# A change to a kernel

A Trainium2 kernel in raw Bass. Each change is traced through the code before it is run; then its result is given, and at the end why.

## The inputs

From the reference program:

~~~python
kernel_name = 'mk_conv_preact_d2_conv_nchw256_b1e158'
_drawn_inputs = setup_inputs
def setup_inputs(seed: int = 0):
    np.random.seed(seed)
    _w = jnp.asarray
    def _rec_inputs():
        import jax
        import jax.numpy as jnp
        _gk = jax.random.key(seed)
        x = -0.000125 + 0.9999 * jax.random.normal(jax.random.fold_in(_gk, 1), (8, 256, 128, 128), jnp.float32)
        return x
    x = _rec_inputs()
    def _L0_conv_setup():
        import jax, jax.numpy as jnp
        import numpy as np
        HEADS = 4
        DIM_HEAD = 32
        EPS = 1e-05
        key = jax.random.key(seed)
        ks = jax.random.split(key, 4)
        B, dim, H, W = (8, 256, 128, 128)
        hidden = HEADS * DIM_HEAD
        x = jax.random.normal(ks[0], (B, dim, H, W), dtype=jnp.float32)
        qkv_w = jax.random.normal(ks[1], (3 * hidden, dim), dtype=jnp.float32) * (1.0 / np.sqrt(dim))
        conv_w = jax.random.normal(ks[2], (dim, hidden), dtype=jnp.float32) * (1.0 / np.sqrt(hidden))
        conv_b = jax.random.normal(ks[3], (dim,), dtype=jnp.float32) * 0.01
        gamma = jnp.ones((dim,), dtype=jnp.float32)
        beta = jnp.zeros((dim,), dtype=jnp.float32)
        return {'x': x, 'qkv_w': qkv_w, 'conv_w': conv_w, 'conv_b': conv_b, 'gamma': gamma, 'beta': beta}
    _L0_conv_all = _L0_conv_setup()
    _L0_conv_in = {k: v for k, v in _L0_conv_all.items() if k in ('qkv_w', 'conv_w', 'conv_b', 'gamma', 'beta', )}
    del _L0_conv_all
    def _L1_conv_setup():
        import jax, jax.numpy as jnp
        import numpy as np
        key = jax.random.key(seed)
        k1, k2, k3, k4 = jax.random.split(key, 4)
        B, C, O, H, W = (32, 256, 256, 56, 56)
        HID = max(C // 16, 8)
        x = jax.random.normal(k1, (B, C, H, W), dtype=jnp.float32)
        w_conv = jax.random.normal(k2, (O, C, 1, 1), dtype=jnp.float32) / np.sqrt(C)
        w_se1 = jax.random.normal(k3, (HID, C), dtype=jnp.float32) / np.sqrt(C)
        w_se_out = jax.random.normal(k4, (O * C, HID), dtype=jnp.float32) / np.sqrt(HID)
        return {'x': x, 'w_conv': w_conv, 'w_se1': w_se1, 'w_se_out': w_se_out}
    _L1_conv_all = _L1_conv_setup()
    _L1_conv_in = {k: v for k, v in _L1_conv_all.items() if k in ('w_conv', 'w_se1', 'w_se_out', )}
    del _L1_conv_all
    return {
        "x": x,
        "L0_conv_qkv_w": _L0_conv_in["qkv_w"],
        "L0_conv_conv_w": _L0_conv_in["conv_w"],
        "L0_conv_conv_b": _L0_conv_in["conv_b"],
        "L0_conv_gamma": _L0_conv_in["gamma"],
        "L0_conv_beta": _L0_conv_in["beta"],
        "L1_conv_w_conv": _L1_conv_in["w_conv"],
        "L1_conv_w_se1": _L1_conv_in["w_se1"],
        "L1_conv_w_se_out": _L1_conv_in["w_se_out"],
    }
def setup_inputs(seed=0):
    import zlib
    import numpy as np
    out = dict(_drawn_inputs(seed))
    spreads = {'L0_conv_gamma': (1.0, 0.6), 'L0_conv_beta': (0.0, 0.1)}
    factors = {'L0_conv_qkv_w': 8.0, 'L0_conv_conv_w': 8.0, 'L0_conv_conv_b': 8.0}
    for name, (base, spread) in spreads.items():
        noise = np.random.default_rng([zlib.crc32(name.encode()), seed]).standard_normal(out[name].shape)
        drawn = base * np.exp(spread * noise) if base else spread * noise
        out[name] = jnp.asarray(drawn.astype(out[name].dtype))
    for name, factor in factors.items():
        out[name] = (out[name] * factor).astype(out[name].dtype)
    return out
~~~

## The kernel

This version passes the check below.

~~~python
import concourse.bass as bass
from concourse import mybir
from contextlib import ExitStack
F32 = mybir.dt.float32
F32R = mybir.dt.float32r
ALU = mybir.AluOpType
ACT = mybir.ActivationFunctionType
AXX = mybir.AxisListType.X
P = 128
HEADS, DH = 4, 32
HID = HEADS * DH
GC = 8
T = 512
NT = T // P
EPS = 1e-5
BIG = 3.0e38
def block_program(nc, x, qkv_w, conv_w, conv_b, gamma, beta, w_conv, w_se1, w_se_out, out):
    B, C, H, W = x.shape
    N = H * W
    NH = C // P
    NCH = N // T
    NPR = NCH // 2
    NQ = NPR // 4
    J = w_se1.shape[0]
    G1 = HID + 1
    x_v = x.rearrange("b (h p) r w -> b p h (r w)", p=P)
    out_v = out.rearrange("b (h p) r w -> b p h (r w)", p=P)
    q_dram = nc.dram_tensor("q_dram", (B, P, N), F32, kind="Internal").ap()
    se_dram = nc.dram_tensor("se_dram", (NH, P, C * J), F32, kind="Internal").ap()
    ctx = ExitStack()
    with ctx:
        def sb(name, shape, dtype=F32):
            return ctx.enter_context(nc.sbuf_tensor(name, shape, dtype))
        def sem(name):
            return ctx.enter_context(nc.semaphore(name))
        x_sb = sb("x_sb", [P, NH, N])
        ident = sb("ident", [P, P])
        ones = sb("ones", [P, P])
        group = sb("group", [P, P])
        headmask = sb("headmask", [P, P])
        powers = sb("powers", [P, NH])
        wqvk = sb("wqvk", [P, 2, NH, 3 * HID], F32R)
        convT = sb("convT", [P, C])
        w1T = sb("w1T", [P, NH, C])
        se1T = sb("se1T", [P, NH, J])
        vecs = sb("vecs", [P, 3, NH])
        work = sb("work", [P, 8 * T])
        e_k = work[:, 0:2 * T].rearrange("p (u n) -> p u n", u=2)
        q_sb = work[:, 2 * T:4 * T].rearrange("p (u a d) -> p u a d", u=2, d=DH)
        qT = work[:, 4 * T:6 * T].rearrange("p (u n) -> p u n", u=2)
        e_kT = work[:, 6 * T:7 * T].rearrange("p (t c) -> p t c", t=NT)
        xn = sb("xn", [P, NH, T])
        xhl = sb("xhl", [P, 2, 2, NH, T], F32R)
        v_sb = sb("v_sb", [P, 2, NT, G1])
        qn = sb("qn", [P, 2, NT, G1])
        qm = sb("qm", [P, NT * HEADS])
        qsum = sb("qsum", [P, NT * HEADS])
        qinv = sb("qinv", [P, 2, NT * HEADS])
        negk = sb("negk", [P, 1])
        negmax = sb("negmax", [P, 2])
        alpha = sb("alpha", [P, 2])
        acc = sb("acc", [P, G1])
        gram = sb("gram", [P, G1])
        bn = sb("bn", [P, NH, NCH, 6])
        mv = sb("mv", [P, NH, 2])
        sm = sb("sm", [P, 24, NH])
        MT = sb("MT", [P, C])
        ctxm = sb("ctxm", [P, P])
        gs = sb("gs", [P, G1])
        pz = sb("pz", [P, C])
        hid = sb("hid", [P, 4, J])
        sq = sb("sq", [P, NH, NCH])
        WB = sb("WB", [P, NH, C])
        WS = sb("WS", [P, 2, NH, C], F32R)
        ql = sb("ql", [P, 2, 2 * T])
        (DEV, SVAR, RR, NB, DELTA, D2, VB, RS, A, TT, CC, SQS, AD, MEAN1, VAR1, DEV1, S1, R1, POOL,
         VEC, DD) = (sm[:, n, :] for n in range(21))
        se_sb = [xhl[:, :, :, :, :].rearrange("p u s h n -> p (u s h n)").bitcast(F32), work[:, :]]
        pooled = pz[:, :].rearrange("p (h c) -> p h c", h=NH)
        wq_raw = work[:, 0:3 * C].rearrange("p (t c) -> p t c", t=3)
        cw_raw = work[:, 3 * C:4 * C].rearrange("p (t c) -> p t c", t=NH)
        w1_raw = work[:, 4 * C:6 * C].rearrange("p (t c) -> p t c", t=NH)
        PS = ctx.enter_context(nc.psum_tensor("PS", [P, 8, T], F32))
        ps_k = PS[:, 0, :]
        ps_qv = [PS[:, 1 + 2 * u:3 + 2 * u, :].rearrange("p a (b c) -> p (a b) c", c=2 * HID)
                 for u in range(2)]
        ps_eT, ps_qT, ps_cg = PS[:, 5, :], PS[:, 6, :], PS[:, 7, :]
        ring = [PS[:, 1 + n, :] for n in range(4)]
        w_in = [sem(f"w_in{n}") for n in range(4)]
        se_out = [sem(f"se_out{n}") for n in range(NH)]
        se_in = [sem(f"se_in{n}") for n in range(NH)]
        pool_step, consts = sem("pool_step"), sem("consts")
        w_tr, w_cp = sem("w_tr"), sem("w_cp")
        x_in = [sem(f"x_in{n}") for n in range(4)]
        out_st = [sem(f"out_st{n}") for n in range(4)]
        q_st = [sem(f"q_st{n}") for n in range(2)]
        q_in = [sem(f"q_in{n}") for n in range(2)]
        sp_passed = sem("sp_passed")
        xh_ready, xl_ready = sem("xh_ready"), sem("xl_ready")
        xn_ready, k_ready, qv_ready = sem("xn_ready"), sem("k_ready"), sem("qv_ready")
        negmax_ready, ek_ready, alpha_ready = sem("negmax_ready"), sem("ek_ready"), sem("alpha_ready")
        q_shift, q_exp, q_inv, qn_ready = sem("q_shift"), sem("q_exp"), sem("q_inv"), sem("qn_ready")
        v_ready, eT_ps, eT_sb = sem("v_ready"), sem("eT_ps"), sem("eT_sb")
        qT_ps, qT_sb, cg_ready, cg_used = sem("qT_ps"), sem("qT_sb"), sem("cg_ready"), sem("cg_used")
        x1h_ready, x1l_ready = sem("x1h_ready"), sem("x1l_ready")
        ring_full, ring_used, sq_done = sem("ring_full"), sem("ring_used"), sem("sq_done")
        s0 = [sem(f"s0_{n}") for n in range(6)]
        s1 = [sem(f"s1_{n}") for n in range(8)]
        s2 = [sem(f"s2_{n}") for n in range(12)]
        block = ctx.enter_context(nc.Block())
        PARTS = ((0, 0), (0, 1), (1, 0))
        RING = 2 * 2 * NCH
        @block.sync
        def _(sp):
            sp.dma_start(wq_raw, qkv_w.rearrange("(t p) c -> p t c", p=P)).then_inc(w_in[0], 16)
            sp.dma_start(cw_raw, conv_w.rearrange("(t p) c -> p t c", p=P)).then_inc(w_in[1], 16)
            sp.dma_start(w1_raw, w_conv.rearrange("(t p) c i j -> p t (c i j)", p=P)).then_inc(w_in[2], 16)
            def load_pair(b, i, u):
                sp.dma_start(x_sb[:, :, bass.ds(i * (8 * T) + u * (2 * T), 2 * T)],
                             x_v[b, :, :, bass.ds(i * (8 * T) + u * (2 * T), 2 * T)]).then_inc(x_in[u], 16)
            with sp.Fori(0, NQ) as i:
                for u in range(4):
                    sp.wait_ge(x_in[u], i * 16)
                    load_pair(0, i, u)
            with nc.allow_non_contiguous_dma("vectors and the squeeze weights, once"):
                for n, v in enumerate((conv_b, gamma, beta)):
                    sp.dma_start(vecs[:, n, :], v.rearrange("(h p) -> p h", p=P)).then_inc(w_in[3], 16)
                    sp.wait_ge(w_in[3], 16 * (n + 1))
                for h in range(NH):
                    sp.dma_start(se1T[:, h, :], w_se1[:, h * P:(h + 1) * P].rearrange("j p -> p j")).then_inc(w_in[3], 16)
                    sp.wait_ge(w_in[3], 16 * (h + 4))
                for h in range(NH):
                    sp.dma_start(se_dram[h].rearrange("p (o j) -> p o j", j=J),
                                 w_se_out.rearrange("(o h p) j -> h p o j", h=NH, p=P)[h]).then_inc(se_out[h], 16)
            def store_pair(b, i, u):
                sp.wait_ge(ring_used, b * RING + i * 16 + (2 * NCH + 4 * (u + 1)) + 3)
                sp.sem_inc(sp_passed, 1)
                sp.wait_ge(out_st[u], b * (NQ * 16) + i * 16)
                sp.sem_inc(sp_passed, 1)
                sp.dma_start(out_v[b, :, :, bass.ds(i * (8 * T) + u * (2 * T), 2 * T)],
                             x_sb[:, :, bass.ds(i * (8 * T) + u * (2 * T), 2 * T)]).then_inc(out_st[u], 16)
            def load_next(b, i, u):
                sp.wait_ge(out_st[u], b * (NQ * 16) + (i + 1) * 16)
                sp.sem_inc(sp_passed, 1)
                sp.wait_ge(x_in[u], b * (NQ * 16) + (i + NQ) * 16)
                sp.sem_inc(sp_passed, 1)
                load_pair(b + 1, i, u)
            def image(b, last):
                with sp.Fori(0, NPR) as i:
                    for u in range(2):
                        sp.wait_ge(qT_sb, b * NCH + i * 2 + u + 1)
                        sp.dma_start(q_dram[b, :, bass.ds(i * (2 * T) + u * T, T)], qT[:, u, :]).then_inc(q_st[u], 16)
                def load_queries(i, u):
                    sp.wait_ge(ring_full, b * RING + i * 8 + u * 4)
                    sp.sem_inc(sp_passed, 1)
                    sp.dma_start(ql[:, u, :], q_dram[b, :, bass.ds(i * (4 * T) + u * (2 * T), 2 * T)])\
                      .then_inc(q_in[u], 16)
                for u in range(2):
                    sp.wait_ge(q_st[u], (b + 1) * (NPR * 16))
                sp.sem_inc(sp_passed, 1)
                for u in range(2):
                    load_queries(0, u)
                sp.wait_ge(s1[0], b + 1)
                sp.sem_inc(sp_passed, 1)
                for h in range(NH):
                    sp.wait_ge(se_out[h], 16)
                    sp.dma_start(se_sb[h], se_dram[h]).then_inc(se_in[h], 16)
                with sp.Fori(1, NPR // 2) as i:
                    for u in range(2):
                        load_queries(i, u)
                if last:
                    with sp.Fori(0, NQ) as i:
                        for u in range(4):
                            store_pair(b, i, u)
                    return
                for u in range(4):
                    store_pair(b, 0, u)
                    if u >= 2:
                        load_next(b, 0, u - 2)
                with sp.Fori(0, NQ - 1) as i:
                    for u in range(4):
                        store_pair(b, i + 1, u)
                        load_next(b, i + (u // 2), (u + 2) % 4)
                for u in range(2, 4):
                    load_next(b, NQ - 1, u)
            with sp.Fori(0, B - 1) as b:
                image(b, False)
            image(B - 1, True)
            for u in range(4):
                sp.wait_ge(out_st[u], B * NQ * 16)
        @block.gpsimd
        def _(pool):
            steps = [0]
            def step(ins):
                steps[0] += 1
                ins.then_inc(pool_step, 1)
                pool.wait_ge(pool_step, steps[0])
            step(nc.gpsimd.memset(ident[:, :], 0.0))
            step(nc.gpsimd.affine_select(out=ident[:, :], in_=ident[:, :], compare_op=ALU.not_equal, fill=1.0,
                                         base=0, pattern=[[-1, P]], channel_multiplier=1))
            step(nc.gpsimd.memset(ones[:, :], 1.0))
            step(nc.gpsimd.memset(powers[:, :], -0.5))
            step(nc.gpsimd.memset(v_sb[:, :, :, HID:G1], 1.0))
            step(nc.gpsimd.memset(qn[:, :, :, HID:G1], 1.0))
            for tile, size, value in ((group, GC, 1.0 / GC), (headmask, DH, float(DH) ** -0.5 / N)):
                step(nc.gpsimd.memset(tile[:, :], value))
                v = tile[:, :].rearrange("p (g s) -> p g s", s=size)
                step(nc.gpsimd.affine_select(out=v, in_=v, compare_op=ALU.is_ge, fill=0.0, base=0,
                                             pattern=[[-size, P // size], [0, size]], channel_multiplier=1))
                step(nc.gpsimd.affine_select(out=v, in_=v, compare_op=ALU.is_ge, fill=0.0, base=size - 1,
                                             pattern=[[size, P // size], [0, size]], channel_multiplier=-1))
            pool.sem_inc(consts, 1)
            with pool.Fori(0, B) as b:
                pool.wait_ge(s0[4], b + 1)
                nc.gpsimd.tensor_tensor(RR, S1, powers[:, :], ALU.pow).then_inc(s0[5], 1)
                c0 = b * NCH
                def low(g, u):
                    pool.wait_ge(xh_ready, g + 1)
                    nc.gpsimd.tensor_tensor(xhl[:, u, 1, :, :], xn[:, :, :], xhl[:, u, 0, :, :].bitcast(F32),
                                            ALU.subtract).then_inc(xl_ready, 1)
                def queries(g, u):
                    pool.wait_ge(q_inv, g + 1)
                    pool.wait_ge(cg_ready, g)
                    nc.gpsimd.tensor_tensor(
                        qn[:, u, :, 0:HID].rearrange("p t (e d) -> p t e d", d=DH),
                        q_sb[:, u, :, :].rearrange("p (t e) d -> p t e d", e=HEADS),
                        qinv[:, u, :].rearrange("p (t e) -> p t e", e=HEADS)[:, :, :, None]
                        .to_broadcast([P, NT, HEADS, DH]), ALU.mult).then_inc(qn_ready, 1)
                low(c0, 0)
                with pool.Fori(0, NPR - 1) as i:
                    low(c0 + i * 2 + 1, 1)
                    queries(c0 + i * 2, 0)
                    low(c0 + i * 2 + 2, 0)
                    queries(c0 + i * 2 + 1, 1)
                low(c0 + (NCH - 1), 1)
                queries(c0 + (NCH - 2), 0)
                queries(c0 + (NCH - 1), 1)
                pool.wait_ge(s1[6], b + 1)
                nc.gpsimd.tensor_tensor(RS, VB, powers[:, :], ALU.pow).then_inc(s1[7], 1)
                pool.wait_ge(s2[4], b + 1)
                nc.gpsimd.tensor_tensor(R1, S1, powers[:, :], ALU.pow).then_inc(s2[5], 1)
                with pool.Fori(0, NPR) as i:
                    for u in range(2):
                        pool.wait_ge(x1h_ready, c0 + i * 2 + u + 1)
                        nc.gpsimd.tensor_tensor(xhl[:, u, 1, :, :], x_sb[:, :, bass.ds(i * (2 * T) + u * T, T)],
                                                xhl[:, u, 0, :, :].bitcast(F32), ALU.subtract).then_inc(x1l_ready, 1)
        @block.scalar
        def _(act):
            def high(g, u):
                act.wait_ge(xn_ready, g + 1)
                act.wait_ge(qv_ready, g)
                nc.scalar.activation(xhl[:, u, 0, :, :], xn[:, :, :], ACT.Copy).then_inc(xh_ready, 1)
            def exp_k(b, g, u):
                act.wait_ge(negmax_ready, g + 1)
                act.wait_ge(eT_ps, g)
                nc.scalar.activation(e_k[:, u, :], ps_k, ACT.Exp, bias=negmax[:, u:u + 1]).then_inc(ek_ready, 1)
                act.wait_ge(cg_used, g)
                nc.scalar.activation(alpha[:, u:u + 1], negmax[:, 1 - u:2 - u], ACT.Exp, scale=-1.0,
                                     bias=negmax[:, u:u + 1]).then_inc(alpha_ready, 1)
            def copy_v(g, u):
                act.wait_ge(q_shift, g + 2)
                act.wait_ge(cg_ready, g)
                nc.scalar.activation(v_sb[:, u, :, 0:HID], ps_qv[u][:, :, HID:2 * HID], ACT.Copy).then_inc(v_ready, 1)
            def exp_q(g, u):
                act.wait_ge(q_shift, g + 2)
                nc.scalar.activation(q_sb[:, u, :, :], q_sb[:, u, :, :], ACT.Exp).then_inc(q_exp, 1)
            def copy_eT(g, u):
                act.wait_ge(eT_ps, g + 2)
                act.wait_ge(cg_ready, g + 1)
                nc.scalar.activation(e_kT[:, :, :], ps_eT.rearrange("p (t c) -> p t c", t=NT), ACT.Copy)\
                  .then_inc(eT_sb, 1)
            def copy_qT(g, u, spilled):
                act.wait_ge(qT_ps, g + 1)
                act.wait_ge(q_st[u], spilled)
                nc.scalar.activation(qT[:, u, :], ps_qT, ACT.Copy).then_inc(qT_sb, 1)
            def image(b):
                c0 = b * NCH
                high(c0, 0)
                high(c0 + 1, 1)
                exp_k(b, c0, 0)
                copy_v(c0, 0)
                exp_q(c0, 0)
                def step(g, u, spilled, more=True):
                    if more:
                        high(g + 1, 1 - u)
                    exp_k(b, g, u)
                    copy_eT(g - 1, 1 - u)
                    copy_v(g, u)
                    copy_qT(g - 1, 1 - u, spilled)
                    exp_q(g, u)
                st0 = b * (NPR * 16)
                with act.Fori(0, NPR - 1) as i:
                    step(c0 + i * 2 + 1, 1, st0 + i * 16)
                    step(c0 + i * 2 + 2, 0, st0 + i * 16)
                step(c0 + (NCH - 1), 1, st0 + (NPR - 1) * 16, False)
                copy_eT(c0 + (NCH - 1), 1)
                copy_qT(c0 + (NCH - 1), 1, st0 + (NPR - 1) * 16)
                act.wait_ge(s1[6], b + 1)
                with act.Fori(0, NPR) as i:
                    for u in range(2):
                        for h in range(NH):
                            n = i * 4 + 2 * u + h
                            act.wait_ge(ring_used, b * RING + n + 4)
                            act.wait_ge(sq_done, b * (2 * NCH) + n)
                            nc.scalar.activation(ps_k, x_sb[:, h, bass.ds(i * (2 * T) + u * T, T)],
                                                 ACT.Square, bias=NB[:, h:h + 1],
                                                 accum_out=sq[:, h, bass.ds(i * 2 + u, 1)]).then_inc(sq_done, 1)
                act.wait_ge(s2[7], b + 1)
                nc.scalar.activation(hid[:, 0, :], ps_qT[:, 8:8 + J], ACT.Exp, scale=-1.0).then_inc(s2[8], 1)
                with act.Fori(0, NPR) as i:
                    for u in range(2):
                        if u == 0:
                            act.wait_ge(s2[9], b + 1)
                        act.wait_ge(ring_full, b * RING + (2 * NCH) + i * 4 + 2 * u + 2)
                        nc.scalar.activation(xhl[:, u, 0, :, :], x_sb[:, :, bass.ds(i * (2 * T) + u * T, T)],
                                             ACT.Copy).then_inc(x1h_ready, 1)
            with act.Fori(0, B) as b:
                image(b)
        @block.tensor
        def _(pe):
            mm = nc.tensor.matmul
            pe.wait_ge(consts, 1)
            for n in range(3):
                pe.wait_ge(w_in[n], 16)
            tr = 0
            for raw_w, blocks in ((wq_raw, 3), (cw_raw, 1), (w1_raw, 2)):
                for h in range(NH):
                    if raw_w is cw_raw:
                        srcs = [cw_raw[:, h, :]]
                    else:
                        srcs = [raw_w[:, t, h * P:(h + 1) * P] for t in range(blocks)]
                    if tr >= 2:
                        pe.wait_ge(w_cp, tr - 1)
                    for t, s in enumerate(srcs):
                        last = nc.tensor.transpose(PS[:, tr % 2, t * P:(t + 1) * P], s, ident[:, :])
                    last.then_inc(w_tr, 1)
                    tr += 1
            pe.wait_ge(w_cp, 6)
            pe.sem_inc(cg_ready, 1)
            pe.sem_inc(eT_ps, 1)
            pe.sem_inc(ring_full, 4)
            def products(g, u):
                pe.wait_ge(xl_ready, g + 1)
                pe.wait_ge(ek_ready, g)
                n = 0
                for h in range(NH):
                    for a, b in PARTS:
                        last = mm(ps_k, wqvk[:, a, h, 2 * HID:3 * HID], xhl[:, u, b, h, :],
                                  start=(n == 0), stop=(n == len(PARTS) * NH - 1))
                        n += 1
                last.then_inc(k_ready, 1)
                pe.wait_ge(v_ready, g)
                for t in range(NT):
                    n = 0
                    for h in range(NH):
                        for a, b in PARTS:
                            last = mm(ps_qv[u][:, t, :], xhl[:, u, a, h, t * P:(t + 1) * P], wqvk[:, b, h, 0:2 * HID],
                                      start=(n == 0), stop=(n == len(PARTS) * NH - 1))
                            n += 1
                last.then_inc(qv_ready, 1)
            def contexts(g, u):
                pe.wait_ge(ek_ready, g + 1)
                pe.wait_ge(eT_sb, g)
                for t in range(NT):
                    last = nc.tensor.transpose(ps_eT[:, t * P:(t + 1) * P], e_k[:, u, t * P:(t + 1) * P], ident[:, :])
                last.then_inc(eT_ps, 1)
                pe.wait_ge(qn_ready, g + 2)
                pe.wait_ge(qT_sb, g)
                for t in range(NT):
                    last = nc.tensor.transpose(ps_qT[:, t * P:(t + 1) * P], qn[:, u, t, 0:HID], ident[:, :])
                last.then_inc(qT_ps, 1)
                pe.wait_ge(cg_used, g + 1)
                for t in range(NT):
                    mm(ps_cg[:, G1:2 * G1], qn[:, u, t, 0:HID], qn[:, u, t, :], start=(t == 0), stop=(t == NT - 1))
                pe.wait_ge(eT_sb, g + 1)
                pe.wait_ge(v_ready, g + 2)
                for t in range(NT):
                    last = mm(ps_cg[:, 0:G1], e_kT[:, t, :], v_sb[:, u, t, :], start=(t == 0), stop=(t == NT - 1))
                last.then_inc(cg_ready, 1)
            with pe.Fori(0, B) as b:
                pe.wait_ge(s0[0], b + 1)
                mm(ps_cg[:, 0:NH], group[:, :], mv[:, :, 0], start=True, stop=True).then_inc(s0[1], 1)
                pe.wait_ge(s0[2], b + 1)
                mm(ps_cg[:, 8:8 + NH], group[:, :], SVAR, start=True, stop=True).then_inc(s0[3], 1)
                c0 = b * NCH
                products(c0, 0)
                with pe.Fori(0, NPR - 1) as i:
                    products(c0 + i * 2 + 1, 1)
                    contexts(c0 + i * 2, 0)
                    products(c0 + i * 2 + 2, 0)
                    contexts(c0 + i * 2 + 1, 1)
                products(c0 + (NCH - 1), 1)
                contexts(c0 + (NCH - 2), 0)
                contexts(c0 + (NCH - 1), 1)
                pe.wait_ge(s1[0], b + 1)
                pe.wait_ge(qT_sb, c0 + NCH)
                mm(ps_qT[:, 0:C], ctxm[:, :], convT[:, :], start=True, stop=True).then_inc(s1[1], 1)
                pe.wait_ge(s1[2], b + 1)
                mm(ps_eT[:, 0:C], gs[:, 0:HID], MT[:, :], start=True, stop=True)
                for h in range(NH):
                    last = mm(ps_qT[:, C + h:C + h + 1], MT[:, h * P:(h + 1) * P], gs[:, HID:G1], start=True, stop=True)
                last.then_inc(s1[3], 1)
                pe.wait_ge(s1[4], b + 1)
                for h in range(NH):
                    last = mm(ps_qT[:, C + 4 + h:C + 5 + h], pz[:, h * P:(h + 1) * P], ones[:, 0:1], start=True, stop=True)
                last.then_inc(s1[5], 1)
                with pe.Fori(0, NPR // 2) as i:
                    for v in range(2):
                        pe.wait_ge(q_in[v], b * (NPR * 8) + i * 16 + 16)
                        for u in range(2):
                            for h in range(NH):
                                n = 2 * u + h
                                pe.wait_ge(ring_used, b * RING + i * 8 + 4 * v + n)
                                mm(ring[n], MT[:, h * P:(h + 1) * P], ql[:, v, u * T:(u + 1) * T],
                                   start=True, stop=True).then_inc(ring_full, 1)
                pe.wait_ge(s2[0], b + 1)
                mm(ps_cg[:, 0:NH], group[:, :], MEAN1, start=True, stop=True).then_inc(s2[1], 1)
                pe.wait_ge(s2[2], b + 1)
                mm(ps_cg[:, 8:8 + NH], group[:, :], SVAR, start=True, stop=True).then_inc(s2[3], 1)
                pe.wait_ge(s2[6], b + 1)
                for h in range(NH):
                    last = mm(ps_qT[:, 8:8 + J], pooled[:, h, :], se1T[:, h, :], start=(h == 0), stop=(h == NH - 1))
                last.then_inc(s2[7], 1)
                pe.wait_ge(s2[9], b + 1)
                for o in range(NH):
                    for h in range(NH):
                        last = mm(ps_cg[:, 16 + o:17 + o], WB[:, h, o * P:(o + 1) * P], VEC[:, h:h + 1],
                                  start=(h == 0), stop=(h == NH - 1))
                last.then_inc(s2[10], 1)
                with pe.Fori(0, NPR) as i:
                    for u in range(2):
                        pe.wait_ge(x1l_ready, c0 + i * 2 + u + 1)
                        for o in range(NH):
                            n = 2 * u + o
                            pe.wait_ge(ring_used, b * RING + (2 * NCH) + i * 4 + n)
                            m = 0
                            for h in range(NH):
                                for a, c in PARTS:
                                    last = mm(ring[n], WS[:, a, h, o * P:(o + 1) * P], xhl[:, u, c, h, :],
                                              start=(m == 0), stop=(m == len(PARTS) * NH - 1))
                                    m += 1
                            last.then_inc(ring_full, 1)
        @block.vector
        def _(dve):
            v_ = nc.vector
            tr = 0
            for dst in (wqvk[:, :, 0, :], wqvk[:, :, 1, :], convT[:, 0:P], convT[:, P:C], w1T[:, 0, :], w1T[:, 1, :]):
                dve.wait_ge(w_tr, tr + 1)
                if tr < 2:
                    for t, c in ((0, 0), (1, 2), (2, 1)):
                        v_.tensor_copy(dst[:, 0, c * HID:(c + 1) * HID], PS[:, tr % 2, t * P:(t + 1) * P])
                    dve.drain()
                    for t, c in ((0, 0), (1, 2), (2, 1)):
                        last = v_.tensor_tensor(dst[:, 1, c * HID:(c + 1) * HID], PS[:, tr % 2, t * P:(t + 1) * P],
                                                dst[:, 0, c * HID:(c + 1) * HID].bitcast(F32), ALU.subtract)
                else:
                    last = v_.tensor_copy(dst, PS[:, tr % 2, 0:dst.shape[1]])
                last.then_inc(w_cp, 1)
                tr += 1
            dve.drain()
            for s, n in ((v_ready, 1), (q_shift, 1), (ring_used, 3), (cg_used, 1)):
                dve.sem_inc(s, n)
            dve.wait_ge(consts, 1)
            dve.wait_ge(w_in[3], 80)
            def stats(b, i, u):
                dve.wait_ge(x_in[u], b * (NQ * 16) + i * 16 + 16)
                for k in range(2):
                    for h in range(NH):
                        v_.bn_stats(bn[:, h, bass.ds(i * 8 + (2 * u + k), 1), :].rearrange("p a s -> p (a s)"),
                                    x_sb[:, h, bass.ds(i * (8 * T) + (2 * u + k) * T, T)])
            def normalise(g, c, u):
                dve.wait_ge(xl_ready, g)
                for h in range(NH):
                    last = v_.tensor_scalar(xn[:, h, :], x_sb[:, h, bass.ds(c, T)], RR[:, h:h + 1],
                                            TT[:, h:h + 1], ALU.mult, ALU.add)
                last.then_inc(xn_ready, 1)
            def maxima(g, u):
                dve.wait_ge(k_ready, g + 1)
                v_.tensor_reduce(negk[:, :], ps_k, axis=AXX, op=ALU.max, negate=True)
                dve.drain()
                dve.wait_ge(alpha_ready, g)
                v_.tensor_tensor(negmax[:, u:u + 1], negmax[:, 1 - u:2 - u], negk[:, :], ALU.min)\
                    .then_inc(negmax_ready, 1)
                dve.wait_ge(qv_ready, g + 2)
                q4 = ps_qv[u][:, :, 0:HID].rearrange("p t (e d) -> p t e d", d=DH)
                qm4 = qm[:, :].rearrange("p (t e) -> p t e", e=HEADS)
                v_.tensor_reduce(qm4, q4, axis=AXX, op=ALU.max)
                dve.drain()
                dve.wait_ge(qn_ready, g)
                v_.tensor_tensor(q_sb[:, u, :, :].rearrange("p (t e) d -> p t e d", e=HEADS), q4,
                                 qm4[:, :, :, None].to_broadcast([P, NT, HEADS, DH]), ALU.subtract)\
                    .then_inc(q_shift, 1)
            def accumulate(g, u):
                dve.wait_ge(cg_ready, g + 2)
                dve.wait_ge(alpha_ready, g + 1)
                v_.scalar_tensor_tensor(acc[:, :], acc[:, :], alpha[:, u:u + 1], ps_cg[:, 0:G1], ALU.mult, ALU.add)
                v_.tensor_tensor(gram[:, :], gram[:, :], ps_cg[:, G1:2 * G1], ALU.add).then_inc(cg_used, 1)
            def sums(g, u):
                dve.wait_ge(q_exp, g + 1)
                v_.tensor_reduce(qsum[:, :], q_sb[:, u, :, :], axis=AXX, op=ALU.add)
                dve.drain()
                v_.reciprocal(qinv[:, u, :], qsum[:, :]).then_inc(q_inv, 1)
            dve.sem_inc(qn_ready, 1)
            dve.sem_inc(qv_ready, 1)
            def final(b, i, u):
                for k in range(2):
                    for h in range(NH):
                        dve.wait_ge(ring_full, b * RING + i * 16 + (2 * NCH + 4 * u + 2 * k + h + 1) + 4)
                        xc = x_sb[:, h, bass.ds(i * (8 * T) + (2 * u + k) * T, T)]
                        v_.scalar_tensor_tensor(xc, ring[2 * k + h], DD[:, h:h + 1], xc, ALU.add, ALU.add)\
                            .then_inc(ring_used, 1)
            def image(b, last):
                c0 = b * NCH
                for u in range(4):
                    stats(b, NQ - 1, u)
                v_.memset(acc[:, :], 0.0)
                v_.memset(gram[:, :], 0.0)
                v_.memset(negmax[:, 1:2], BIG)
                dve.drain()
                for h in range(NH):
                    ins = v_.bn_aggr(mv[:, h, :], bn[:, h, :, :].rearrange("p c s -> p (c s)"))
                ins.then_inc(s0[0], 1)
                dve.drain()
                v_.tensor_scalar(NB, mv[:, :, 0], -1.0, None, ALU.mult)
                dve.wait_ge(s0[1], b + 1)
                v_.tensor_tensor(DEV, mv[:, :, 0], ps_cg[:, 0:NH], ALU.subtract)
                dve.drain()
                v_.tensor_tensor(D2, DEV, DEV, ALU.mult)
                dve.drain()
                v_.tensor_tensor(SVAR, mv[:, :, 1], D2, ALU.add).then_inc(s0[2], 1)
                dve.wait_ge(s0[3], b + 1)
                v_.tensor_scalar(S1, ps_cg[:, 8:8 + NH], EPS, None, ALU.add).then_inc(s0[4], 1)
                v_.tensor_copy(TT, ps_cg[:, 0:NH])
                dve.drain()
                dve.wait_ge(s0[5], b + 1)
                v_.scalar_tensor_tensor(TT, TT, -1.0, RR, ALU.mult, ALU.mult)
                dve.drain()
                normalise(c0, 0, 0)
                normalise(c0 + 1, T, 1)
                maxima(c0, 0)
                sums(c0, 0)
                with dve.Fori(0, NPR - 1) as i:
                    g = c0 + i * 2
                    normalise(g + 2, i * (2 * T) + 2 * T, 0)
                    maxima(g + 1, 1)
                    accumulate(g, 0)
                    sums(g + 1, 1)
                    normalise(g + 3, i * (2 * T) + 3 * T, 1)
                    maxima(g + 2, 0)
                    accumulate(g + 1, 1)
                    sums(g + 2, 0)
                maxima(c0 + (NCH - 1), 1)
                accumulate(c0 + (NCH - 2), 0)
                sums(c0 + (NCH - 1), 1)
                dve.drain()
                accumulate(c0 + (NCH - 1), 1)
                dve.drain()
                v_.reciprocal(DEV[:, 0:1], acc[:, HID:G1])
                v_.tensor_scalar(gs[:, :], gram[:, :], 1.0 / N, None, ALU.mult)
                dve.drain()
                v_.scalar_tensor_tensor(ctxm[:, :], acc[:, 0:HID], DEV[:, 0:1], headmask[:, :], ALU.mult, ALU.mult)\
                    .then_inc(s1[0], 1)
                dve.wait_ge(s1[1], b + 1)
                v_.tensor_copy(MT[:, :], ps_qT[:, 0:C]).then_inc(s1[2], 1)
                dve.wait_ge(s1[3], b + 1)
                v_.tensor_copy(DELTA, ps_qT[:, C:C + NH])
                dve.drain()
                v_.tensor_tensor(pz[:, :], MT[:, :], ps_eT[:, 0:C], ALU.mult).then_inc(s1[4], 1)
                v_.tensor_tensor(D2, DELTA, DELTA, ALU.mult)
                dve.drain()
                dve.wait_ge(s1[5], b + 1)
                v_.tensor_tensor(VAR1, ps_qT[:, C + 4:C + 4 + NH], D2, ALU.subtract)
                dve.drain()
                v_.tensor_scalar(VB, VAR1, 0.0, EPS, ALU.max, ALU.add).then_inc(s1[6], 1)
                v_.tensor_tensor(TT, vecs[:, 0, :], DELTA, ALU.add)
                dve.wait_ge(s1[7], b + 1)
                v_.tensor_tensor(A, RS, vecs[:, 1, :], ALU.mult)
                dve.drain()
                v_.tensor_tensor(TT, vecs[:, 0, :], TT, ALU.subtract)
                v_.tensor_tensor(AD, A, DELTA, ALU.mult)
                dve.drain()
                v_.tensor_tensor(CC, TT, A, ALU.mult)
                v_.tensor_tensor(MEAN1, mv[:, :, 0], AD, ALU.add)
                dve.drain()
                v_.tensor_tensor(CC, CC, vecs[:, 2, :], ALU.add)
                dve.drain()
                v_.tensor_tensor(MEAN1, MEAN1, CC, ALU.add)
                v_.tensor_tensor(D2, AD, AD, ALU.mult)
                with dve.Fori(0, NPR) as i:
                    for u in range(2):
                        for h in range(NH):
                            n = 2 * u + h
                            dve.wait_ge(ring_full, b * RING + i * 4 + n + 5)
                            xc = x_sb[:, h, bass.ds(i * (2 * T) + u * T, T)]
                            v_.scalar_tensor_tensor(xc, ring[n], A[:, h:h + 1], xc, ALU.mult, ALU.add)\
                                .then_inc(ring_used, 1)
                dve.drain()
                dve.wait_ge(s1[6], b + 1)
                ins = v_.tensor_copy(TT, MEAN1)
                ins.then_inc(s2[0], 1)
                dve.wait_ge(sq_done, (b + 1) * (2 * NCH))
                v_.tensor_reduce(SQS, sq[:, :, :], axis=AXX, op=ALU.add)
                dve.drain()
                v_.scalar_tensor_tensor(VAR1, SQS, 1.0 / N, D2, ALU.mult, ALU.subtract)
                dve.wait_ge(s2[1], b + 1)
                v_.tensor_tensor(DEV1, MEAN1, ps_cg[:, 0:NH], ALU.subtract)
                v_.tensor_tensor(VEC, CC, ps_cg[:, 0:NH], ALU.subtract)
                dve.drain()
                v_.tensor_tensor(D2, DEV1, DEV1, ALU.mult)
                dve.drain()
                v_.tensor_tensor(SVAR, VAR1, D2, ALU.add).then_inc(s2[2], 1)
                dve.wait_ge(s2[3], b + 1)
                v_.tensor_scalar(S1, ps_cg[:, 8:8 + NH], EPS, None, ALU.add).then_inc(s2[4], 1)
                dve.wait_ge(s2[5], b + 1)
                v_.tensor_tensor(POOL, DEV1, R1, ALU.mult)
                v_.tensor_tensor(VEC, VEC, R1, ALU.mult)
                dve.drain()
                for h in range(NH):
                    ins = v_.tensor_scalar(pooled[:, h, :], ones[:, :], POOL[:, h:h + 1], None, ALU.mult)
                ins.then_inc(s2[6], 1)
                dve.wait_ge(s2[8], b + 1)
                v_.tensor_scalar(hid[:, 1, :], hid[:, 0, :], 1.0, None, ALU.add)
                dve.drain()
                v_.reciprocal(hid[:, 2, :], hid[:, 1, :])
                dve.drain()
                v_.tensor_tensor(hid[:, 3, :], ps_qT[:, 8:8 + J], hid[:, 2, :], ALU.mult)
                dve.drain()
                for h in range(NH):
                    dve.wait_ge(se_in[h], (b + 1) * 16)
                for j in range(J):
                    for h in range(NH):
                        v_.scalar_tensor_tensor(WB[:, h, :], se_sb[h].rearrange("p (o j) -> p o j", j=J)[:, :, j],
                                                hid[:, 3, j:j + 1], w1T[:, h, :] if j == 0 else WB[:, h, :],
                                                ALU.mult, ALU.add)
                    dve.drain()
                for h in range(NH):
                    v_.tensor_scalar(WS[:, 0, h, :], WB[:, h, :], R1[:, h:h + 1], None, ALU.mult)
                dve.drain()
                for h in range(NH):
                    ins = v_.scalar_tensor_tensor(WS[:, 1, h, :], WB[:, h, :], R1[:, h:h + 1],
                                                  WS[:, 0, h, :].bitcast(F32), ALU.mult, ALU.subtract)
                ins.then_inc(s2[9], 1)
                dve.wait_ge(s2[10], b + 1)
                v_.tensor_tensor(DD, CC, ps_cg[:, 16:16 + NH], ALU.add)
                dve.drain()
                for u in range(4):
                    final(b, 0, u)
                with dve.Fori(0, NQ - 1) as i:
                    for u in range(4):
                        final(b, i + 1, u)
                        if not last:
                            stats(b + 1, i, u)
                dve.drain()
            with dve.Fori(0, NQ - 1) as i:
                for u in range(4):
                    stats(0, i, u)
            with dve.Fori(0, B - 1) as b:
                image(b, False)
            image(B - 1, True)
_INS = ["x", "L0_conv_qkv_w", "L0_conv_conv_w", "L0_conv_conv_b", "L0_conv_gamma", "L0_conv_beta",
        "L1_conv_w_conv", "L1_conv_w_se1", "L1_conv_w_se_out"]
def kernel(**inputs):
    import numpy as _np
    import concourse.bacc as _bacc
    from concourse import mybir as _mybir
    from concourse.bass_utils import run_bass_kernel_spmd as _run
    nc = _bacc.Bacc("TRN2", target_bir_lowering=False, num_devices=1)
    arrays, args = {}, []
    for name in _INS:
        a = _np.ascontiguousarray(inputs[name])
        arrays[f"in_{name}"] = a
        args.append(nc.dram_tensor(f"in_{name}", a.shape, _mybir.dt.from_np(a.dtype), kind="ExternalInput").ap())
    shape = arrays["in_x"].shape
    args.append(nc.dram_tensor("out_x2", shape, _mybir.dt.float32, kind="ExternalOutput").ap())
    block_program(nc, *args)
    r = _run(nc, [arrays], core_ids=[0])
    return r.results[0]["out_x2"]
~~~

## The check

Each version is built for the chip and then run in the instruction-level simulator with its race detector on. The run must end, and the outputs must be finite and agree with the reference within bounds. A version can fail by a data race, a semaphore race, a deadlock, NaN or inf, wrong values, a read of memory that it has not written, or a refusal by the build. The simulator fills memory that was never written with NaN and refuses most reads of bytes that still belong to an earlier tile.

## Change 1, to the kernel above

~~~diff
--- before.py
+++ after.py
@@ -103,6 +103,7 @@
         v_ready, eT_ps, eT_sb = sem("v_ready"), sem("eT_ps"), sem("eT_sb")
         qT_ps, qT_sb, cg_ready, cg_used = sem("qT_ps"), sem("qT_sb"), sem("cg_ready"), sem("cg_used")
         x1h_ready, x1l_ready = sem("x1h_ready"), sem("x1l_ready")
+        x1_used = sem("x1_used")
         ring_full, ring_used, sq_done = sem("ring_full"), sem("ring_used"), sem("sq_done")
         s0 = [sem(f"s0_{n}") for n in range(6)]
         s1 = [sem(f"s1_{n}") for n in range(8)]
@@ -241,9 +242,11 @@
                 nc.gpsimd.tensor_tensor(R1, S1, powers[:, :], ALU.pow).then_inc(s2[5], 1)
                 with pool.Fori(0, NPR) as i:
                     for u in range(2):
-                        pool.wait_ge(x1h_ready, c0 + i * 2 + u + 1)
-                        nc.gpsimd.tensor_tensor(xhl[:, u, 1, :, :], x_sb[:, :, bass.ds(i * (2 * T) + u * T, T)],
-                                                xhl[:, u, 0, :, :].bitcast(F32), ALU.subtract).then_inc(x1l_ready, 1)
+                        for h in range(NH):
+                            pool.wait_ge(x1h_ready, c0 * 2 + i * 4 + 2 * u + h + 1)
+                            nc.gpsimd.tensor_tensor(xhl[:, u, 1, h, :], x_sb[:, h, bass.ds(i * (2 * T) + u * T, T)],
+                                                    xhl[:, u, 0, h, :].bitcast(F32), ALU.subtract)\
+                              .then_inc(x1l_ready, 1)
         @block.scalar
         def _(act):
             def high(g, u):
@@ -309,11 +312,12 @@
                 nc.scalar.activation(hid[:, 0, :], ps_qT[:, 8:8 + J], ACT.Exp, scale=-1.0).then_inc(s2[8], 1)
                 with act.Fori(0, NPR) as i:
                     for u in range(2):
-                        if u == 0:
-                            act.wait_ge(s2[9], b + 1)
-                        act.wait_ge(ring_full, b * RING + (2 * NCH) + i * 4 + 2 * u + 2)
-                        nc.scalar.activation(xhl[:, u, 0, :, :], x_sb[:, :, bass.ds(i * (2 * T) + u * T, T)],
-                                             ACT.Copy).then_inc(x1h_ready, 1)
+                        for h in range(NH):
+                            if u == h == 0:
+                                act.wait_ge(s2[9], b + 1)
+                            act.wait_ge(x1_used, c0 * 2 + i * 4 + 2 * u + h + 1)
+                            nc.scalar.activation(xhl[:, u, 0, h, :], x_sb[:, h, bass.ds(i * (2 * T) + u * T, T)],
+                                                 ACT.Copy).then_inc(x1h_ready, 1)
             with act.Fori(0, B) as b:
                 image(b)
         @block.tensor
@@ -429,17 +433,19 @@
                 last.then_inc(s2[10], 1)
                 with pe.Fori(0, NPR) as i:
                     for u in range(2):
-                        pe.wait_ge(x1l_ready, c0 + i * 2 + u + 1)
                         for o in range(NH):
-                            n = 2 * u + o
-                            pe.wait_ge(ring_used, b * RING + (2 * NCH) + i * 4 + n)
-                            m = 0
-                            for h in range(NH):
-                                for a, c in PARTS:
-                                    last = mm(ring[n], WS[:, a, h, o * P:(o + 1) * P], xhl[:, u, c, h, :],
-                                              start=(m == 0), stop=(m == len(PARTS) * NH - 1))
-                                    m += 1
-                            last.then_inc(ring_full, 1)
+                            pe.wait_ge(ring_used, b * RING + (2 * NCH) + i * 4 + 2 * u + o)
+                        for h in range(NH):
+                            pe.wait_ge(x1l_ready, c0 * 2 + i * 4 + 2 * u + h + 1)
+                            for o in range(NH):
+                                for m, (a, c) in enumerate(PARTS):
+                                    last = mm(ring[2 * u + o], WS[:, a, h, o * P:(o + 1) * P], xhl[:, u, c, h, :],
+                                              start=(h == 0 and m == 0), stop=(h == NH - 1 and m == len(PARTS) - 1))
+                                if h == NH - 1:
+                                    last.then_inc(ring_full, 1)
+                                elif o == NH - 1:
+                                    last.then_inc(x1_used, 1)
+                        pe.sem_inc(x1_used, 1)
         @block.vector
         def _(dve):
             v_ = nc.vector
@@ -461,7 +467,6 @@
             for s, n in ((v_ready, 1), (q_shift, 1), (ring_used, 3), (cg_used, 1)):
                 dve.sem_inc(s, n)
             dve.wait_ge(consts, 1)
-            dve.wait_ge(w_in[3], 80)
             def stats(b, i, u):
                 dve.wait_ge(x_in[u], b * (NQ * 16) + i * 16 + 16)
                 for k in range(2):
@@ -555,6 +560,7 @@
                 dve.drain()
                 accumulate(c0 + (NCH - 1), 1)
                 dve.drain()
+                dve.wait_ge(w_in[3], 80)
                 v_.reciprocal(DEV[:, 0:1], acc[:, HID:G1])
                 v_.tensor_scalar(gs[:, :], gram[:, :], 1.0 / N, None, ALU.mult)
                 dve.drain()
~~~

### Trace

1. Hunks in order.
   - A new semaphore, `x1_used`.
   - Pool: the low-part subtraction of the last convolution is split per h. Its wait on `x1h_ready` and its increments of `x1l_ready` go from one to two per 512-column tile.
   - Scalar: the high-part copy is split per h. The `ring_full` wait becomes `act.wait_ge(x1_used, c0 * 2 + i * 4 + 2 * u + h + 1)`.
   - Tensor: h becomes the outer loop over ring banks `2u` and `2u+1`. Both `ring_used` waits come first, `x1l_ready` is waited per h, and `x1_used` is raised after h=0 and again by `pe.sem_inc`.
   - Vector: `dve.wait_ge(w_in[3], 80)` moves from the preamble into `image`, before `reciprocal(DEV...)`.

2. Sizes: H=W=128, so N=16384, NCH=32, NPR=16, NQ=4, NH=2, RING=128. For b=0, c0=0.

3. The moved wait. `w_in[3]` guards `vecs` (three loads) and `se1T` (two loads), 5*16=80. Is either read before the new place? The first vector read of `vecs` is `v_.tensor_tensor(TT, vecs[:, 0, :], DELTA, ALU.add)`, after `s1[6]`, which comes later than the new wait. `normalise` uses only `RR` and `TT`, the latter made from `ps_cg`. `se1T` is read by the tensor engine after `pe.wait_ge(s2[6], b + 1)`, and the vector engine raises `s2[6]` after the wait too. The sync queue issues the five loads without needing anything from the vector engine. The move is harmless, and from image 1 on the wait is already met.

4. Everything up to the last loop. The phase-1 products, contexts, the MT matmuls and the affine pass on `x_sb` are untouched. `ring_full` gets 4 at the start plus 64 from `MT` matmuls, so 68. `ring_used` gets 3 plus 64, so 67. The squares wait `ring_used` up to n+4 = 67 and pass. `s2[0]` to `s2[10]` keep their chain: `WS` is complete at `s2[9]`, and `DD` needs `s2[10]`, which the tensor engine raises before its last loop. So all engines can reach the changed loops.

5. Counts on the new chains, assuming they run. Each tile raises `x1h_ready` by 2 and `x1l_ready` by 2. The pool wait for b=0, i=0, u=0, h=0 is 1; for i=8, u=1, h=1 it is 32+2+1+1=36; for i=15, u=1, h=1 it is 60+4=64, which equals 32 tiles times 2. For b=1, `c0*2` = 64, the total of the first image. These two agree.

6. Tensor waits on the ring. At i=0, u=0 they are 64 and 65; at u=1 they are 66 and 67; all are met by 67. At i=1, u=0 they are 68 and 69, which need two `final` passes. `final` for the first chunk waits for `ring_full` at 64+1+4=69 and 70, met by the two group ends of tile 0. The bank reuse is ordered, and the accumulation groups of one tile lie in two different banks, so the start flag of one does not clear the bits of the other.

7. What raises `x1_used`? The printed lines have two: `last.then_inc(x1_used, 1)` at h=0, o=1, and `pe.sem_inc(x1_used, 1)` at the end of the tile. Both are inside the tensor loop. The preamble raises `cg_ready` by 1, `eT_ps` by 1 and `ring_full` by 4. The vector preamble's tuple is `v_ready`, `q_shift`, `ring_used`, `cg_used`, and later `qn_ready` and `qv_ready`. None names `x1_used`. Its value on entry to the first last-loop is 0.

8. First trip by hand, b=0, i=0, u=0, h=0. Scalar passes `act.wait_ge(s2[9], 1)`, then waits for `x1_used` at 0+0+0+0+1 = 1. Value: 0. `xhl[:, 0, 0, 0, :]` is not written and `x1h_ready` stays 0.

9. Who could make it 1? The tensor engine, but its first increment is after `pe.wait_ge(x1l_ready, 0 + 0 + 0 + 0 + 1)`. `x1l_ready` is raised by the pool engine after `pool.wait_ge(x1h_ready, 1)`. `x1h_ready` is raised by the scalar copy stuck in step 8. The circle is scalar, tensor, pool, scalar, each at its first trip.

10. Was the replaced wait credited? The old one was `ring_full` >= `b*128 + 64 + i*4 + 2u + 2`, that is 66 at i=0, u=0 and 68 at u=1, both met by 68. At i=1, u=0 it was 70, which needs tile 0. The old count carried the lead of two tiles through the initial 4. The new index has the same step of two per tile but starts from 1 with no credit, so tile 0 would need the increment that tile 0 itself produces. Suspicion confirmed.

11. Could an earlier image leave credit? b=0 is the first, and `x1_used` has no other user, so no.

12. Do the others escape? Vector waits in `final(b, 0, 0)` for `ring_full` at 69 with 68 present. Sync waits in `store_pair(0, 0, 0)` for `ring_used` at 64+4+3=71 with 67 present. All five queues stand still.

13. The rest of the tensor change. The plain `pe.sem_inc(x1_used, 1)` follows matmuls that still read `xhl[:, u, :, 1, :]`. By the Trainium skill's page "PSUM — Partial Sum Buffer", a sequencer-only increment waits only for dispatch of prior engine instructions, not their completion. It would therefore not prove that the h=1 reads are over, and a later scalar overwrite could race. This is only reachable once the circle is broken.

14. Operand legality. `xhl[:, u, 1, h, :]` is 128 by 512 in SBUF, legal for pool, with no PSUM operand. Scalar's output is also SBUF float32r as before. One more semaphore adds little to the count. No build objection appears.

15. Could a race be reported before the hang? Before image 0's last loop only the moved `w_in[3]` wait differs, and step 3 closes it. The changed loops issue no new access before they block.

16. Forecast by rank: the first and certain event is the circular wait in image 0 on `x1_used` at 1 while it is 0, on every schedule. The dispatch-only increment of step 13 is second and is not reached. The run is expected to stop as a deadlock.

Verdict before the run: it deadlocks (chance of passing: 2 in 100).

### Result

The version deadlocked.

~~~text
DeadlockException: Deadlock detected!
simulate(): machine quiescent with 18 timeline(s) still parked — deadlock:
  Core 0: PE waits for PL, PL waits for ACT, ACT waits for PE.
  The program has branches, so an instruction said to be still to come may never run.
  Core 0: PE is stuck at I-1424 (Matmult, kernel.py:442): x1l_ready (Sem145) is 0 and must be >= 1. PL I-708 (TensorTensor, kernel.py:247) would add 1, but comes 1 instruction after I-3194, where PL is stuck; 3 more instructions would add to it.
  Core 0: PL is stuck at I-3194 (FusedRegOps, just before kernel.py:247): x1h_ready (Sem144) is 0 and must be >= 1. ACT I-1002 (Activation, kernel.py:319) would add 1, but 
~~~

## Trying a fix

Steps 7 to 9 found this: ACT waits for `x1_used` without credit, so `x1h_ready` (Sem144) is 0 where PL needs 1, and `x1l_ready` (Sem145) is 0 where PE needs 1. The message's ACT line is cut. Step 13's dispatch-only increment needs mending too: h=1 returns to completion-backed `ring_full`.

~~~diff
--- before.py
+++ after.py
@@ -316,5 +316,8 @@
                             if u == h == 0:
                                 act.wait_ge(s2[9], b + 1)
-                            act.wait_ge(x1_used, c0 * 2 + i * 4 + 2 * u + h + 1)
+                            if h < NH - 1:
+                                act.wait_ge(x1_used, c0 + i * 2 + u + 1)
+                            else:
+                                act.wait_ge(ring_full, b * RING + (2 * NCH) + i * 4 + 2 * u + 2)
                             nc.scalar.activation(xhl[:, u, 0, h, :], x_sb[:, h, bass.ds(i * (2 * T) + u * T, T)],
                                                  ACT.Copy).then_inc(x1h_ready, 1)
@@ -344,4 +347,5 @@
             pe.sem_inc(eT_ps, 1)
             pe.sem_inc(ring_full, 4)
+            pe.sem_inc(x1_used, 2)
             def products(g, u):
                 pe.wait_ge(xl_ready, g + 1)
@@ -446,5 +450,4 @@
                                 elif o == NH - 1:
                                     last.then_inc(x1_used, 1)
-                        pe.sem_inc(x1_used, 1)
         @block.vector
         def _(dve):
~~~

`x1_used` now starts at 2 and rises once per tile, so the h=0 copy of tile k waits for k+1, which proves that tile k-2's h=0 matmuls completed. The h=1 copy waits for `ring_full` at 66, 68, 70, which allows two tiles and then needs the same bank pair finished. Each image adds 32, matching `c0`. The remaining risk is a second fault in the split loops, but their other counts and the `x_sb` overwrite order agree. Chance of passing: 91 in 100.

The patched version passed the check.

The pass confirms that the credited waits end the deadlock, with values within bounds and no race reported; the patched version was not run on a chip. The patch cures the fault. It keeps the per-h split and gives up only `x1_used` for h=1, whose `ring_full` wait follows that half's last reads. The removed `pe.sem_inc(x1_used, 1)` was mended in the same patch, and no run tested it alone.

## Why change 1 failed

The rule that decides the case comes from the code: a wait that stands ahead of every increment of its semaphore in a circle of engines needs its first trips' targets met beforehand, by credit from outside the loop or by an index that starts at the semaphore's starting value. Before the change these copies were protected by `pe.sem_inc(ring_full, 4)`. The replaced wait asked for 66 and 68 for the first two tiles, and both were met by 68. A chip would hang too, since no increment can arrive.

The trace in hindsight. The forecast was right, and by the real cause. Steps 7 to 9 decided it, and step 10 explains it by the lost credit of 4 in `ring_full`.

Step 6 is false in "which need two `final` passes": one `final` call raises `ring_used` four times, and 68 and 69 need only its first two updates from 67, at `ring_full` 69 and 70.

The result settles step 15's doubt: the run stopped as a deadlock, with no race reported before it.

Step 13's second fault, the increment on dispatch only, was not reached by the failing run. The patched version does not have it: the h=1 copy waits on `ring_full`, attached to the last matmul of a group. For tile t that wait asks 66 + 2t against 68 plus two per finished tile, so from t = 2 on tile t-2 must be finished.

To carry over. When a wait moves from a semaphore seeded in the preamble to a new one, work out the first trip's target against the new one's starting value and place each increment relative to the waiter. Where the increment frees an operand buffer of matmuls, check that it is attached to the last matmul that reads it or to a later one, and is not a separate `sem_inc` with neither a drain nor a wait for their completion before it.
